# A change to a kernel

A Trainium2 kernel in raw Bass. Each change is traced through the code before it is run; then its result is given, and at the end why.

## The inputs

From the reference program:

~~~python
kernel_name = 'mk_seq_postln_d1_jaxref_r4_906d6c'
~~~

The reference program's inputs, by name, type and shape:

~~~text
L0_attn_x: float32 [8, 512, 256]
L0_attn_W_in: float32 [256, 768]
L0_attn_b_in: float32 [768]
L0_attn_short_w: float32 [768, 3]
L0_attn_short_b: float32 [768]
L0_attn_W1: float32 [3, 64]
L0_attn_b1: float32 [64]
L0_attn_f1: float32 [64]
L0_attn_W2: float32 [64, 64]
L0_attn_b2: float32 [64]
L0_attn_f2: float32 [64]
L0_attn_W3: float32 [64, 256]
L0_attn_b3: float32 [256]
L0_attn_filter_bias: float32 [256]
L0_attn_W_out: float32 [256, 256]
L0_attn_b_out: float32 [256]
L0_ffn_gate_w: float32 [16, 256]
L0_ffn_w1: float32 [16, 128, 256]
L0_ffn_w3: float32 [16, 128, 256]
L0_ffn_w2: float32 [16, 256, 128]
L0_ffn_sw1: float32 [128, 256]
L0_ffn_sw3: float32 [128, 256]
L0_ffn_sw2: float32 [256, 128]
~~~

## The kernel

This version passes the check below. Parts that the changes do not touch are left out, as marked.

~~~python
from contextlib import ExitStack
import numpy as np
import concourse.bass as bass
from concourse import mybir
F32 = mybir.dt.float32
F32R = mybir.dt.float32r
I32 = mybir.dt.int32
U32 = mybir.dt.uint32
ALU = mybir.AluOpType
ACT = mybir.ActivationFunctionType
AXX = mybir.AxisListType.X
P = 128
B, L, D = 8, 512, 256
TT = L // P
DC = D // P
UC = 3 * DC
NF = L // 2 // P
HF = 64
E, TOPK, HID = 16, 4, 128
PARTS = TOPK + 1
NTOK = B * L
ROW = D + 2
UNROLL = 8
AT_H, AT_A, AT_Y = 2, 4, 5
PAIRS = UNROLL // 2
RING = 2 * UNROLL
# ... lines 27 to 33 left out
TFULL = (CUTS[0] * L * TOPK - E * (P - 1)) // P // UNROLL
GTILE = [CUTS[1] * L * TOPK // P // UNROLL * UNROLL]
GTILE.append(NTILE - GTILE[0])
SPARE = NTILE - B * L * TOPK // P
REGION = B * L + P
NROWS = E * REGION + SPARE * P
SEG = NCLASS * E
W13, W2 = E * DC * 2 * HID, E * D
# ... lines 42 to 47 stand in the diff
PI2_HI, PI2_MID, PI2_LO = 6.28125, 0.0019350051879882812, 3.019916050561733e-07
PI_MAX = 3.1415925
def shape_constants():
    n = np.concatenate([np.arange(0, L, 2), np.arange(1, L, 2)])
# ... lines 52 to 83 left out
def after(eng, sem, value):
    if not isinstance(value, int) or value > 0:
        eng.wait_ge(sem, value)
# ... lines 87 to 90 left out
def build(nc, io, out):
    ctx = ExitStack()
    with ctx:
        def sb(name, shape, dt=F32):
            return ctx.enter_context(nc.sbuf_tensor(name, shape, dt))
        def sem(name):
            return ctx.enter_context(nc.semaphore(name))
        rows_d = nc.dram_tensor("expert_rows", [NROWS, ROW], F32, kind="Internal").ap()
        parts_d = nc.dram_tensor("token_parts", [NTOK * PARTS + NPAD, D], F32, kind="Internal").ap()
        w_out = sb("w_out", [P, DC, D])
# ... lines 101 to 106 stand in the diff
        fpar = sb("fpar", [HF, 4])
        bout = sb("bout", [P, D])
        ident = sb("ident", [P, P])
        tri = sb("tri", [P, P])
# ... lines 111 to 113 left out
        dest = sb("dest", [P, TT * TOPK], I32)
# ... lines 115 to 131 left out
        row = sb("row", [P, TT, TOPK, ROW])
        x1T = sb("x1T", [P, DC, L])
# ... lines 134 to 146 left out
        aT = sb("aT", [P, L])
# ... lines 148 to 168 left out
        tab_row = bout[0:1, 0:NTILE].bitcast(I32)
        tab_e = sb("tab_e", [1, 2 * AT_Y + NTILE + 2 * UNROLL], I32)
        pad_row = sb("pad_row", [1, E], I32)
# ... lines 172 to 180 stand in the diff
            w_in_lo = ab_("w_in_lo", [P, DC, 3 * D], F32R)
            xT_hi = ab_("xT_hi", [P, DC, L], F32R)
            xT = as_read("xT", [P, DC, L])
            xT_lo = ab_("xT_lo", [P, DC, L], F32R)
            spec = ab_("spec", [P, NF, 2, 2 * D])
            even = ab_("even", [P, NF, 2 * D])
            V = ab_("V", [P, 2, 2 * D])
# ... lines 188 to 218 stand in the diff
                             "ld_ffn", "ld_moe", "ld_route", "ld_dump"))
        ld_xT, ld_xhi, pool_xlo = sem("ld_xT"), sem("ld_xhi"), sem("pool_xlo")
        first_hi, first_lo = sem("first_hi"), sem("first_lo")
        ld_xtok = sem("ld_xtok")
        ln_bn, ln_mv, ln_var, ln_sd, ln_rstd, ln_nmr = (
            sem(n) for n in ("ln_bn", "ln_mv", "ln_var", "ln_sd", "ln_rstd", "ln_nmr"))
        k_mm, k_arg, k_sin, k_filt, k_fwd, k_even, k_sum, zeroed = (
            sem(n) for n in ("k_mm", "k_arg", "k_sin", "k_filt", "k_fwd", "k_even", "k_sum", "zeroed"))
        pe_u, pe_fwd, pe_y, pe_x1T, pe_gate, pe_h, pe_zT, pe_o, pe_sh, pe_rank = (
            sem(n) for n in ("pe_u", "pe_fwd", "pe_y", "pe_x1T", "pe_gate", "pe_h", "pe_zT", "pe_o",
                             "pe_sh", "pe_rank"))
        act_u, act_s, act_even, act_x1T, act_exp, act_silu, act_zT, act_x1, act_row = (
            sem(n) for n in ("act_u", "act_s", "act_even", "act_x1T", "act_exp", "act_silu", "act_zT", "act_x1", "act_row"))
        dve_V, dve_mul, dve_prod, dve_Y, dve_conv, dve_z, dve_y, dve_lg, dve_aT, dve_top, dve_r, dve_acc, dve_slot, dve_row = (
            sem(n) for n in ("dve_V", "dve_mul", "dve_prod", "dve_Y", "dve_conv", "dve_z", "dve_y", "dve_lg", "dve_aT", "dve_top",
# ... lines 234 to 240 stand in the diff
        t_xT, t_h, t_aT, t_y = (sem(n) for n in ("t_xT", "t_h", "t_aT", "t_y"))
# ... lines 242 to 248 stand in the diff
        end_mv, end_var, end_root, end_nmr = (sem(n) for n in ("end_mv", "end_var", "end_root", "end_nmr"))
        end_ld = [sem(f"end_ld{t}") for t in range(TT)]
        pe_sum, act_sum = sem("pe_sum"), sem("act_sum")
        ARG_N, TOP_N, SLOT_N = 7, 2 * TT + 4, 5
        TAB_AT = ((0, 3, 7, 11), (17, 22, 26, 30))
        ZEROED = 8 + UC
        BATCH_ROWS = 16 * TT * TOPK
# ... lines 256 to 288 left out
        def has_next(i):
            return not (isinstance(i, int) and i >= B - 1)
        def two_next(i):
            return not (isinstance(i, int) and i >= B - 2)
        def is_end(i):
            return isinstance(i, int) and i == B - 1
        def has_this(i):
            return not (isinstance(i, int) and i == B)
        def x1_bank(i, c):
            return c if is_end(i) else 6 + c
# ... lines 299 to 305 stand in the diff
                    turn(g, j, q, h, *b)
                    if b:
                        last(*b, 2 * j)
# ... lines 309 to 340 left out
        def _(sp):
# ... lines 342 to 371 left out
            def body(i, q, h):
# ... lines 373 to 376 left out
                if isinstance(i, int) and i == LAST_B + 1:
# ... lines 378 to 381 left out
                    for n in range(NPART):
                        sp.dma_start(w13_lo[:, n * PART:(n + 1) * PART].bitcast(F32).rearrange("p (e c n) -> p e c n", e=k, c=DC),
                                     io["w13"][n * k:(n + 1) * k].rearrange("e (c p) n -> p e c n", p=P)).then_inc(ld_w13[n], 16)
                    sp.wait_ge(pe_fwd, 2 * NF * B)
                    sp.wait_ge(dve_Y, 2 * NF * B)
                    sp.dma_start(w2_lo[:, :].bitcast(F32).rearrange("p (e d) -> p e d", e=E),
                                 io["w2"].rearrange("e h d -> h e d")).then_inc(ld_w2, 16)
                    table_row(0)
                if has_next(i):
                    sp.wait_ge(dve_r, 2 * (i + 1))
# ... lines 392 to 396 left out
            sp.wait_ge(scattered, BATCH_ROWS * CUTS[0])
            sp.wait_ge(tab_ready, 32)
            sp.wait_ge(dve_r, 2 * B)
            first_row, pad_at, calls = [], [], []
            def turn(g, j, q, h, *b):
                if not back(g, j, q, h, 0):
# ... lines 403 to 409 stand in the diff
                    first_row[:] = load_several(sp, tab_row[0:1, bass.ds(g * UNROLL, UNROLL)], UNROLL,
                                                f"row{len(calls)}", NROWS - P)
                after(sp, t_a, 2 * (g * PAIRS + j + 1) - RING)
                for u in (2 * j, 2 * j + 1):
                    sp.dma_start(xt[:, q * UNROLL + u, :], rows_d[bass.ds(first_row[u], P), :]).then_inc(ld_xt[q * UNROLL + u], 16)
                if isinstance(g, int) and 3 <= g < 3 + SPREAD:
# ... lines 416 to 459 left out
        def _(pool):
# ... lines 461 to 485 left out
            def body(i, q, h):
                if is0(i):
                    pool.dma_start(w13_hi[:, :].rearrange("p (e c n) -> p e c n", e=E, c=DC),
                                   io["w13"].rearrange("e (c p) n -> p e c n", p=P)).then_inc(ld_moe, 16)
                    pool.dma_start(w2_hi[:, :].rearrange("p (e d) -> p e d", e=E),
                                   io["w2"].rearrange("e h d -> h e d")).then_inc(ld_moe, 16)
# ... lines 492 to 499 left out
                if not is0(i):
                    pool.wait_ge(dve_slot, SLOT_N * i)
                    pool.wait_ge(dve_row, 3 * i)
                    late = isinstance(i, int) and i >= B - 1
# ... lines 504 to 506 left out
                    for n in range(TT * TOPK):
                        if late and n % TOPK == 0:
                            pool.wait_ge(act_row, TT * (i - 1) + n // TOPK + 1)
                        scatter(n, 1 - q, row_of(i - 1))
# ... lines 511 to 517 stand in the diff
                if pair:
                    _, v, q_, _, k = pair
                    pool.wait_ge(t_goes, k + 1)
                    pool.wait_ge(t_yc, k + 1)
                    pool.sem_inc(pool_seen, 1)
                    for u in (2 * v, 2 * v + 1):
                        pool.indirect_dma_start(
                            out=parts_d,
                            out_offset=bass.IndirectOffsetOnAxis(ap=goes[:, q_ * UNROLL + u:q_ * UNROLL + u + 1].bitcast(U32), axis=0),
                            in_=ty[:, u, :], in_offset=None
# ... lines 528 to 544 left out
        def _(pe_e):
            te_ = nc.tensor
            def forward(f, src, done, i=0):
                for s in range(2):
# ... lines 549 to 551 left out
                    for part in range(2):
                        for t in range(2):
                            mm = te_.matmul(ps[:, part * D:(part + 1) * D],
# ... lines 555 to 557 left out
            def project_u(i, pieces=range(UC)):
                for n in pieces:
# ... lines 560 to 570 left out
                    for c in range(DC):
                        for part, (w, x) in enumerate(((w_in_hi, xT_hi), (w_in_lo, xT_hi), (w_in_hi, xT_lo))):
                            mm = te_.matmul(bank[n % 2][:, :], w[:, c, m * P:(m + 1) * P], x[:, c, :],
                                            start=(c == 0 and part == 0), stop=(c == DC - 1 and part == 2))
                    mm.then_inc(pe_u, 1)
            def first_piece(m):
                for part, (w, x) in enumerate(((w_in_hi, xT_hi), (w_in_lo, xT_hi), (w_in_hi, xT_lo))):
                    pe_e.wait_ge(first_lo if part else first_hi, (2 + DC, DC, DC + 1)[part])
                    for c in range(DC):
                        mm = te_.matmul(bank[0][:, :], w[:, c, m * P:(m + 1) * P], x[:, c, :],
                                        start=(c + part == 0), stop=(c == DC - 1 and part == 2))
                mm.then_inc(pe_u, 1)
            def transpose_z(i):
# ... lines 584 to 587 left out
                for t in range(TT):
                    at = t // 2 + (t % 2) * 2 * P
                    for c in range(DC):
                        mm = te_.transpose(bank[zT_bank(i) + t // 2][:, (t % 2) * D + c * P:(t % 2) * D + (c + 1) * P],
# ... lines 592 to 594 left out
            def project_out(i):
                pe_e.wait_ge(dve_y, DC * (i + 1))
                for t in range(TT):
                    for c in range(DC):
                        mm = te_.matmul(bank[4 + t // 2][:, (t % 2) * D:(t % 2 + 1) * D],
                                        yx[:, c, t * P:(t + 1) * P], w_out[:, c, :],
                                        start=(c == 0), stop=(c == DC - 1))
                    if t % 2:
                        mm.then_inc(pe_o, 1)
            pe_e.wait_ge(ld_net, 16 * 3)
            te_.matmul(bank[4][0:HF, :], fw1, pe, start=True, stop=True).then_inc(k_mm, 1)
# ... lines 606 to 608 left out
            te_.matmul(bank[5][0:HF, :], fw2, h1T, start=True, stop=True).then_inc(k_mm, 1)
# ... lines 610 to 613 left out
            for t in range(TT):
                at = t // 2 + (t % 2) * 2 * P
                mm = te_.matmul(bank[2 + t // 2][:, (t % 2) * D:(t % 2 + 1) * D], h2T[:, at:at + 2 * P - 1:2],
                                fw3, start=True, stop=True)
                if t % 2:
                    mm.then_inc(k_mm, 1)
# ... lines 620 to 630 left out
            def body(i, q, h):
                if has_this(i):
                    pe_e.wait_ge(act_zT, 2 * (i + 1))
                    after(pe_e, dve_aT, i - 1)
                    for f in range(NF):
                        if is0(i):
                            pe_e.wait_ge(k_sum, 2 * (f + 1))
# ... lines 638 to 643 stand in the diff
                        gates(i)
                if has_this(i):
                    after(pe_e, dve_r, 2 * i)
                    for f in range(NF):
                        pe_e.wait_ge(dve_Y, 2 * (NF * i + f + 1))
                        for c in range(DC):
                            for s in range(2):
                                for part in range(2):
                                    mm = te_.matmul(bank[4 + c][:, s * 2 * P:(s + 1) * 2 * P],
                                                    Y[:, f, s, part * D + c * P:part * D + (c + 1) * P],
                                                    inv[:, part * NF + f, s * 2 * P:(s + 1) * 2 * P],
                                                    start=(f + s + part == 0), stop=(f == NF - 1 and s + part == 2))
                            if f == NF - 1:
                                mm.then_inc(pe_y, 1)
                if is_end(i):
                    ranks(i, 6)
                    project_out(i)
# ... lines 661 to 669 stand in the diff
                if has_next(i):
                    transpose_z(i + 1)
                if has_this(i) and not is_end(i):
                    project_out(i)
# ... lines 674 to 679 stand in the diff
                    pe_e.wait_ge(dve_acc, 2 * (i - 1))
                elif has_this(i):
                    pe_e.wait_ge(dve_V, 2 * NF * (i + 1))
                else:
                    pe_e.wait_ge(dve_slot, SLOT_N * (i - 1))
                for c in range(DC):
                    for t in range(TT):
                        mm = te_.transpose(bank[x1_bank(i, c)][:, t * P:(t + 1) * P],
                                           x1[1 - q][:, t, c * P:(c + 1) * P], ident[:, :])
                    mm.then_inc(pe_x1T, 1)
            def gates(i, to=0):
                pe_e.wait_ge(act_x1T, 2 * i)
                if has_next(i):
                    pe_e.wait_ge(act_u, UC * (i + 2))
                    after(pe_e, dve_acc, 2 * (i - 1))
                for t in range(TT):
                    for c in range(DC):
                        mm = te_.matmul(bank[to][:, t * E:(t + 1) * E], x1T[:, c, t * P:(t + 1) * P],
                                        gate[:, c, :], start=(c == 0), stop=(c == DC - 1))
                mm.then_inc(pe_gate, 1)
# ... lines 700 to 713 stand in the diff
            def ranks(i, to):
                pe_e.wait_ge(dve_top, TOP_N * i)
                if has_next(i):
                    pe_e.wait_ge(act_zT, 2 * (i + 2))
                for s in range(TT + 1):
                    at = TT - s
                    mm = te_.matmul(bank[to][:, 0:(TT + 1) * E], (ones if s else tri)[:, :],
                                    maskp[:, at:at + TT + 1, :].rearrange("p t e -> p (t e)"),
                                    start=(s == 0), stop=(s == TT))
                mm.then_inc(pe_rank, 1)
# ... lines 724 to 730 stand in the diff
                te_.matmul(ps, x_hi, w_lo, start=False, stop=False)
                return te_.matmul(ps, x_lo, w_hi, start=False, stop=last)
            expert, calls, summed = [], [], []
            def load_experts(g):
                calls.append(g)
                n = 2 * (PAIRS - AT_H + AT_Y)
                expert[:] = load_several(pe_e, tab_e[0:1, bass.ds(g * UNROLL, n)], n, f"expert{len(calls)}", E - 1)
            def turn(g, j, q, h, *b):
# ... lines 739 to 741 left out
                if pair:
                    _, v, _, _, k = pair
                    if isinstance(k, int) and k == 0:
                        pe_e.wait_ge(dve_slot, SLOT_N * B)
# ... lines 746 to 748 left out
                    for a in range(2):
                        mm = te_.transpose(bank[4 + v % 2][:, a * P:(a + 1) * P], ta[:, v % 2, a, :], ident[:, :])
                    mm.then_inc(t_aT, 1)
                pair = back(g, j, q, h, AT_H)
# ... lines 753 to 760 stand in the diff
                        for c in range(DC):
                            at = bass.ds(e * (DC * 2 * HID) + c * 2 * HID, 2 * HID)
                            mm = products((w13_hi[:, at], w13_lo[:, at]),
# ... lines 764 to 774 stand in the diff
                        for c in range(DC):
                            mm = te_.transpose(bank[j % 2][:, (a * DC + c) * P:(a * DC + c + 1) * P], xt[:, at, c * P:(c + 1) * P],
                                               ident[:, :])
                    mm.then_inc(t_xT, 1)
                pair = back(g, j, q, h, AT_Y)
                if pair:
                    _, v, _, _, k = pair
                    if isinstance(k, int) and k == 0:
                        pe_e.wait_ge(dve_acc, 2 * B)
                    pe_e.wait_ge(t_alo, k + 1)
                    for a in range(2):
                        at = bass.ds(expert[2 * j + a] * D, D)
                        mm = products((w2_hi[:, at], w2_lo[:, at]), (taT_hi[:, v % 2, a, :], taT_lo[:, v % 2, a, :]),
                                      bank[6 + v % 2][:, a * D:(a + 1) * D], True, True)
                    mm.then_inc(t_y, 1)
# ... lines 790 to 792 left out
            def sum_one(b, t):
# ... lines 794 to 802 left out
                for k in range(PARTS):
                    mm = te_.matmul(bank[4 + t // 2][:, 0:D], ident[:, :], part[k], start=(k == 0), stop=(k == PARTS - 1))
                mm.then_inc(pe_sum, 1)
# ... lines 806 to 814 left out
        def _(act):
            sc = nc.scalar
# ... lines 817 to 829 left out
            def short_conv(i, q):
                def first_tap(n):
# ... lines 832 to 840 left out
                    sc.activation(dst, up[n][:, 0:L], ACT.Identity, bias=s_b[:, m:m + 1],
                                  scale=tap(0, m)).then_inc(act_s, 1)
# ... lines 843 to 855 left out
            def x0_taps(i):
                after(act, dve_prod, 2 * NF * i)
                for n in range(VC, UC):
                    sc.activation(prodA[:, n - VC, :], up[n][:, 1:L + 1], ACT.Identity, scale=tap(1, ORDER[n])).then_inc(act_tap, 1)
                act.wait_ge(act_s, UC * (i + 1))
                for n in range(VC, UC):
                    act.wait_ge(act_tap, 2 * DC * i + n - VC + 1)
                    sc.activation(up[n][:, 2:], up[n][:, 2:], ACT.Identity, scale=tap(2, ORDER[n])).then_inc(act_tap, 1)
            def store_acc(i, q):
                act.wait_ge(dve_acc, 2 * (i + 1))
                sc.dma_start(parts_d[bass.ds(i * L * PARTS, L * PARTS), :].rearrange("(t p k) d -> p t k d", p=P, k=PARTS)[:, :, TOPK, :],
                             acc[:, :, :]).then_inc(stored[q], 16)
            def copy_zT(i):
                after(act, pe_fwd, 2 * NF * i)
                for h in range(2):
                    act.wait_ge(pe_zT, 2 * i + h + 1)
                    sc.copy(zt[:, 2 * h:2 * h + 2, :].rearrange("p t d -> p (t d)"), bank[zT_bank(i) + h][:, :]).then_inc(act_zT, 1)
            def copy_even(n, f, src, done):
                act.wait_ge(src, 2 * (NF * n + f) + 1)
                after(act, dve_V, 2 * (NF * (n - 1) + f + 1))
                sc.copy(even[:, f, :], bank[SUMS[f][0]][:, :]).then_inc(done, 1)
# ... lines 877 to 881 left out
            def body(i, q, h):
                if has_this(i):
                    copy_even(i, 0, pe_fwd, act_even)
                if not is0(i):
                    act.wait_ge(ln_nmr, i)
                    after(act, dve_acc, 2 * (i - 2))
                    for t in range(TT):
                        sc.activation(x1[1 - q][:, t, :], r[:, t, :], ACT.Identity, bias=nmr[:, t:t + 1],
                                      scale=rstd[:, t:t + 1]).then_inc(act_x1, 1)
                if has_this(i):
                    copy_even(i, 1, pe_fwd, act_even)
                if has_this(i) and not (is0(i) or is1(i)):
# ... lines 894 to 920 stand in the diff
                    fill_rows(i - 1, 1 - q)
# ... lines 922 to 936 stand in the diff
            def turn(g, j, q, h, *b):
                pair = back(g, j, q, h, AT_A)
                if pair:
                    _, v, _, _, k = pair
                    act.wait_ge(t_aT, k + 1)
                    sc.copy(taT_hi[:, v % 2, :, :].rearrange("p a t -> p (a t)"), bank[4 + v % 2][:, 0:2 * P]).then_inc(t_ahi, 1)
                pair = back(g, j, q, h, AT_H)
                if pair:
                    _, v, _, _, k = pair
                    act.wait_ge(t_h, k + 1)
                    sc.activation(tsl[:, v % 2, :, :], bank[2 + v % 2][:, :].rearrange("p (a n) -> p a n", a=2)[:, :, 0:HID],
                                  ACT.Silu).then_inc(t_sl, 1)
                if b and j == 1:
                    copy_sum(b[0], b[1], 1)
                pair = back(g, j, q, h, 0)
                if pair:
# ... lines 953 to 958 stand in the diff
                    sc.copy(goes[:, at:at + 2], xt[:, at:at + 2, D + 1].bitcast(I32)).then_inc(t_goes, 1)
                pair = back(g, j, q, h, AT_Y)
                if pair:
                    g_, v, _, _, k = pair
                    act.wait_ge(t_y, k + 1)
                    for u in (2 * v, 2 * v + 1):
                        after(act, res_out[u], 16 * g_)
                    sc.copy(ty[:, 2 * v:2 * v + 2, :].rearrange("p a d -> p (a d)"), bank[6 + v % 2][:, :]).then_inc(t_yc, 1)
            def copy_sum(b, q, t):
                act.wait_ge(pe_sum, pe_sums(b, t))
                sc.copy(s1[q][:, t, :], bank[4 + t // 2][:, 0:D]).then_inc(act_sum, 1)
            def finish(b, q, h, half):
# ... lines 971 to 973 left out
                for t in range(half * END_HALF, (half + 1) * END_HALF):
                    sc.activation(ob[q][:, t, :], s1[q][:, t, :], ACT.Identity, bias=nmr[:, t:t + 1],
                                  scale=rstd[:, t:t + 1]).then_inc(act_x1, 1)
            def store(b, q):
                act.wait_ge(act_x1, TT * (B + b + 1))
                sc.dma_start(out[bass.ds(b, 1)].rearrange("o (t p) d -> p (o t) d", p=P), ob[q]).then_inc(stored[q], 16)
# ... lines 980 to 988 left out
            def end():
# ... lines 990 to 997 left out
                for n in range(END_HALF):
                    sc.activation(ob[q][:, n, :], s1[q][:, n, :], ACT.Identity, bias=nmr[:, n:n + 1],
                                  scale=rstd[:, n:n + 1]).then_inc(act_x1, 1)
# ... lines 1001 to 1004 left out
                sc.activation(ob[q][:, t, :], s1[q][:, t, :], ACT.Identity, bias=nmr[:, t:t + 1],
                              scale=rstd[:, t:t + 1]).then_inc(act_x1, 1)
            tiles(act, turn, 2, None, last, end)
        @block.vector
        def _(dve):
# ... lines 1010 to 1097 left out
            def product(i, f):
# ... lines 1099 to 1107 left out
                ve.tensor_tensor(prodA[:, :, :], V[:, :, :], spec[:, f, :, :], ALU.mult).then_inc(dve_mul, 1)
                ve.tensor_tensor(split(prodB[:, :, :]), split(V[:, :, :]), split(spec[:, f, :, :])[:, :, ::-1, :],
                                 ALU.mult).then_inc(dve_mul, 1)
# ... lines 1111 to 1118 left out
            def body(i, q, h):
# ... lines 1120 to 1128 left out
                if is_end(i):
                    top(i)
                if has_this(i):
                    after(dve, pe_o, 2 * i)
                    for c in range(DC):
                        dve.wait_ge(pe_y, DC * i + c + 1)
                        dve.wait_ge(pool_conv, 2 * DC * (i + 1))
                        ve.scalar_tensor_tensor(yx[:, c, :].rearrange("p (m s) -> p m s", s=2),
                                                bank[4 + c][:, :].rearrange("p (s m) -> p m s", s=2), f_bias[:, c:c + 1],
                                                x0[q][:, c, :].rearrange("p (m s) -> p m s", s=2),
# ... lines 1139 to 1168 stand in the diff
                    top(i)
                    gated(i)
                residual(i)
                if not is0(i):
                    add_shared(i, q, h)
                norm_scales(i)
                if not is0(i):
                    slots(i, q, h, 6)
                    end_rows(i - 1)
            def low13(n):
                if n % (PART // LOW) == 0:
                    dve.wait_ge(ld_w13[n // (PART // LOW)], 16)
                at = slice(n * LOW, (n + 1) * LOW)
                ve.tensor_tensor(w13_lo[:, at], w13_lo[:, at].bitcast(F32), w13_hi[:, at].bitcast(F32),
                                 ALU.subtract).then_inc(lo_made, 1)
            def low2(n):
                if n == 0:
                    dve.wait_ge(ld_w2, 16)
                at = slice(n * LOW, (n + 1) * LOW)
                ve.tensor_tensor(w2_lo[:, at], w2_lo[:, at].bitcast(F32), w2_hi[:, at].bitcast(F32),
                                 ALU.subtract).then_inc(lo_made, 1)
            def logits(i, at=0):
                lgt = bank[at][:, 0:TT * E].rearrange("p (t e) -> p t e", e=E)
                dve.wait_ge(pe_gate, i)
                ve.tensor_reduce(out=lmax[:, :], in_=lgt, axis=AXX, op=ALU.max).then_inc(dve_lg, 1)
                dve.wait_ge(dve_lg, 2 * i - 1)
                ve.tensor_tensor(lg[:, :, :], lgt, lmax[:, :].unsqueeze(2).broadcast_to([P, TT, E]),
                                 ALU.subtract).then_inc(dve_lg, 1)
            def top(i):
                n0 = TOP_N * (i - 1)
                dve.wait_ge(act_exp, i)
                dve.sem_inc(dve_seen, 1)
                for t in range(TT):
                    ve.max(m8[:, t, :], ex[:, t, :]).then_inc(dve_top, 1)
                dve.wait_ge(dve_top, n0 + TT)
                ve.tensor_reduce(out=den[:, :], in_=m8[:, :, 0:TOPK], axis=AXX, op=ALU.add).then_inc(dve_top, 1)
                for t in range(TT):
                    ve.max_index(i8[:, t, :], m8[:, t, :], ex[:, t, :]).then_inc(dve_top, 1)
                dve.wait_ge(dve_top, n0 + 2 * TT + 1)
                ve.reciprocal(rden[:, :], den[:, :]).then_inc(dve_top, 1)
                ve.tensor_tensor(onehot[:, :, :, :],
                                 eidx[:, :].unsqueeze(1).unsqueeze(1).broadcast_to([P, TT, TOPK, E]),
                                 i8[:, :, 0:TOPK].unsqueeze(3).broadcast_to([P, TT, TOPK, E]),
                                 ALU.is_equal).then_inc(dve_top, 1)
                dve.wait_ge(dve_top, n0 + 2 * TT + 3)
                after(dve, pe_rank, i - 1)
                ve.tensor_reduce(out=maskp[:, TT:2 * TT, :], in_=onehot[:, :, :, :].rearrange("p t k e -> p t e k"),
# ... lines 1216 to 1222 stand in the diff
                    dve.wait_ge(pe_sh, 2 * (i - 1) + a + 1)
                    ve.tensor_tensor(acc[:, 2 * a:2 * a + 2, :], bank[at + a][:, :].rearrange("p (t d) -> p t d", d=D),
                                     x1[1 - q][:, 2 * a:2 * a + 2, :], ALU.add).then_inc(dve_acc, 1)
            def slots(i, q, h, at):
                n0 = SLOT_N * (i - 1)
                rank = bank[at][:, 0:(TT + 1) * E].rearrange("p (t e) -> p t e", e=E)
                dve.wait_ge(pe_rank, i)
                ve.tensor_tensor(slot_e[:, :, :], rank[:, 0:TT, :], base[:, :].unsqueeze(1).broadcast_to([P, TT, E]),
                                 ALU.add).then_inc(dve_slot, 1)
                dve.wait_ge(dve_slot, n0 + 1)
                ve.tensor_tensor(base[:, :], base[:, :], rank[:, TT, :], ALU.add).then_inc(dve_slot, 1)
                ve.tensor_tensor(onehot[:, :, :, :], onehot[:, :, :, :],
                                 slot_e[:, :, :].unsqueeze(2).broadcast_to([P, TT, TOPK, E]), ALU.mult).then_inc(dve_slot, 1)
                dve.wait_ge(dve_slot, n0 + 3)
                ve.tensor_reduce(out=slot_f[:, :], in_=onehot[:, :, :, :].rearrange("p t k e -> p (t k) e"),
                                 axis=AXX, op=ALU.add).then_inc(dve_slot, 1)
                dve.wait_ge(dve_slot, n0 + 4)
                ve.tensor_copy(slot[1 - q][:, :], slot_f[:, :]).then_inc(dve_slot, 1)
                if not isinstance(i, int) and q == 0:
                    ve.tensor_copy(cuts[:, 0:2, :], cuts[:, 2:3, :].broadcast_to([P, 2, E])).then_inc(cut_made, 1)
                    dve.wait_ge(cut_made, 2 * h - 3)
                    dve.wait_ge(dve_slot, n0 + 2)
# ... lines 1245 to 1247 left out
            def residual(i):
                after(dve, act_x1, TT * i)
                dve.wait_ge(pool_xb, i + 1)
                for a in range(2):
                    dve.wait_ge(pe_o, 2 * i + a + 1)
                    ve.tensor_tensor(r[:, 2 * a:2 * a + 2, :].rearrange("p t d -> p (t d)"), bank[4 + a][:, :],
                                     xtok[:, 2 * a:2 * a + 2, :].rearrange("p t d -> p (t d)"), ALU.add).then_inc(dve_r, 1)
                dve.wait_ge(dve_r, 2 * (i + 1))
                for t in range(TT):
                    norm_stats(r, t)
# ... lines 1258 to 1264 stand in the diff
                               ).then_inc(dve_row, 1)
                dve.wait_ge(dve_row, 3 * i + 2)
                ve.tensor_scalar(dest[:, :], dest[:, :], L * PARTS, None, ALU.add).then_inc(dve_row, 1)
            def table(g, parts=range(4)):
# ... lines 1269 to 1304 left out
            def turn(g, j, q, h, *b):
# ... lines 1306 to 1315 left out
                if pair:
                    _, v, q_, _, k = pair
                    dve.wait_ge(t_sl, k + 1)
                    for a in range(2):
                        ve.scalar_tensor_tensor(ta[:, v % 2, a, :], bank[2 + v % 2][:, (2 * a + 1) * HID:(2 * a + 2) * HID],
                                                xt[:, q_ * UNROLL + 2 * v + a, D:D + 1], tsl[:, v % 2, a, :],
                                                ALU.mult, ALU.mult).then_inc(t_a, 1)
                pair = back(g, j, q, h, 0)
                if pair:
                    _, v, _, _, k = pair
                    dve.wait_ge(t_xhi, k + 1)
# ... lines 1327 to 1332 stand in the diff
                else:
                    dve.wait_ge(ld_last[t], 16 * (b + 1))
                dve.wait_ge(act_x1, TT * (B + b - 1))
                n = dve_adds(b, t)
                dst, src = s1[q][:, t, :], yb_end[t] if is_last(b) else yb[t]
                fifth = acc[:, t, :] if is_last(b) else src[:, TOPK * D:PARTS * D]
                ve.tensor_tensor(src[:, 0:2 * D], src[:, 0:2 * D], src[:, 2 * D:4 * D], ALU.add).then_inc(f_add, 1)
                dve.wait_ge(f_add, n + 1)
                ve.tensor_tensor(dst, src[:, 0:D], src[:, D:2 * D], ALU.add).then_inc(f_add, 1)
# ... lines 1342 to 1348 left out
            def norm_end(b):
                dve.wait_ge(f_root, b + 1)
                ve.scalar_tensor_tensor(nmr[:, :], msum[:, :], -0.5, rstd[:, :], ALU.mult, ALU.mult).then_inc(ln_nmr, 1)
            def half_var(half):
# ... lines 1353 to 1359 left out
                ve.tensor_tensor(mdiff[:, at], mdiff[:, at], mdiff[:, at], ALU.mult).then_inc(end_mv, 1)
                dve.wait_ge(end_mv, n + 3)
                ve.tensor_scalar(var[:, at], var[:, at], 1.0 / D, EPS, ALU.mult, ALU.add).then_inc(end_mv, 1)
                dve.wait_ge(end_mv, n + 5)
                ve.scalar_tensor_tensor(var[:, at], mdiff[:, at], 0.25, var[:, at], ALU.mult, ALU.add).then_inc(end_var, 1)
            def half_end(half):
                at = slice(half * END_HALF, (half + 1) * END_HALF)
                dve.wait_ge(end_root, half + 1)
                ve.scalar_tensor_tensor(nmr[:, at], msum[:, at], -0.5, rstd[:, at], ALU.mult, ALU.mult).then_inc(end_nmr, 1)
# ... lines 1369 to 1429 left out
~~~

## The check

Each version is built for the chip and then run in the instruction-level simulator with its race detector on. The run must end, and the outputs must be finite and agree with the reference within bounds. A version can fail by a data race, a semaphore race, a deadlock, NaN or inf, wrong values, a read of memory that it has not written, or a refusal by the build. The simulator fills memory that was never written with NaN and refuses most reads of bytes that still belong to an earlier tile.

## Change 1, to the kernel above

~~~diff
--- before.py
+++ after.py
@@ -42,6 +42,10 @@
 NPART = 4
 PART = W13 // NPART
 LOW = 1024
+PIECE = 512
+LOW_BANKS = (0, 1, 5, 4, 5, 0, 1, 4)
+GAP = 48
+LOW_PE = W13 - len(LOW_BANKS) * PIECE
 NPAD = (E + SPARE) * P
 EPS = 1e-5
 ROUND = 1.5 * 2.0 ** 23
@@ -101,6 +105,10 @@
         gate = sb("gate", [P, DC, E])
         sw13 = sb("sw13", [P, DC, 2 * HID])
         sw2 = sb("sw2", [P, D])
+        def as_read(name, shape, dt=F32):
+            with nc.sbuf_tensor(name, shape, dt) as place:
+                return place
+        end_parts = as_read("end_parts", [P, TT * TOPK * D])
         w13_hi = sb("w13_hi", [P, W13], F32R)
         w2_hi = sb("w2_hi", [P, W2], F32R)
         chan = sb("chan", [P, 5 * UC + DC])
@@ -172,9 +180,6 @@
         with ExitStack() as half:
             def ab_(name, shape, dt=F32):
                 return half.enter_context(nc.sbuf_tensor(name, shape, dt))
-            def as_read(name, shape):
-                with nc.sbuf_tensor(name, shape, F32) as place:
-                    return place
             up = [ab_(f"up{q}", [P, L + 2]) for q in range(UC)]
             w_in_hi = ab_("w_in_hi", [P, DC, 3 * D], F32R)
             w_in = as_read("w_in", [P, DC, 3 * D])
@@ -188,31 +193,36 @@
             x1c = ab_("x1c", [P, DC, L])
             vc = ab_("vc", [P, DC, L])
             zt = ab_("zt", [P, TT, D])
+            x0 = [ab_("x0_0", [P, DC, L])]
+            row_end = ab_("row_end", [P, TT * TOPK * (ROW - D)])
             prodA = ab_("prodA", [P, 2, 2 * D])
             prodB = ab_("prodB", [P, 2, 2 * D])
-            x0 = [ab_(f"x0_{q}", [P, DC, L]) for q in range(2)]
+            x0.append(ab_("x0_1", [P, DC, L]))
             Y = ab_("Y", [P, NF, 2, 2 * D])
             mats = ab_("mats", [P, TT + 2 * NF, L])
             fwd, inv = mats[:, 0:TT, :], mats[:, TT:, :]
             yx = ab_("yx", [P, DC, L])
         w13_lo = sb("w13_lo", [P, W13], F32R)
         w2_lo = sb("w2_lo", [P, W2], F32R)
-        xt = sb("xt", [P, RING, ROW])
+        gap = sb("gap", [P, GAP])
+        row_last = sb("row_last", [P, TT, TOPK, ROW])
         goes = sb("goes", [P, RING], I32)
+        aT_last = as_read("aT_last", [P, L])
         ty = sb("ty", [P, UNROLL, D])
         ta = sb("ta", [P, 2, 2, HID])
+        minus = as_read("minus", [P, P], F32R)
         tsl = sb("tsl", [P, 2, 2, HID])
         xtT_hi = sb("xtT_hi", [P, 2, 2, DC, P], F32R)
         xtT_lo = sb("xtT_lo", [P, 2, 2, DC, P], F32R)
         taT_hi = sb("taT_hi", [P, 2, 2, P], F32R)
         taT_lo = sb("taT_lo", [P, 2, 2, P], F32R)
-        row_last = sb("row_last", [P, TT, TOPK, ROW])
+        xt = sb("xt", [P, RING, ROW])
         later = row_last[:, :, :, :].rearrange("p t k r -> p (t k r)")
         ob = [later[:, 0:TT * D].rearrange("p (t d) -> p t d", d=D), xtok[:, :, :]]
         more_parts = later[:, TT * D:(TT + PARTS) * D]
         yb = [early[:, t * PARTS * D:(t + 1) * PARTS * D] for t in range(TT - 1)] + [more_parts]
         s1 = [r, x1[0]]
-        yb_end = [w13_hi[:, t * TOPK * D:(t + 1) * TOPK * D].bitcast(F32) for t in range(TT)]
+        yb_end = [end_parts[:, t * TOPK * D:(t + 1) * TOPK * D] for t in range(TT)]
         bank = [ctx.enter_context(nc.psum_tensor(f"bank{q}", [P, 512], F32)) for q in range(8)]
         ld_net, ld_net2, ld_decay, ld_ident, ld_win, ld_chan, ld_fwd, ld_inv, ld_out, ld_ffn, ld_moe, ld_route, ld_dump = (
             sem(n) for n in ("ld_net", "ld_net2", "ld_decay", "ld_ident", "ld_win", "ld_chan", "ld_fwd", "ld_inv", "ld_out",
@@ -234,7 +244,7 @@
                              "dve_r", "dve_acc", "dve_slot", "dve_row"))
         pool_xb, pool_conv, pool_seen, dve_seen = (sem(n) for n in ("pool_xb", "pool_conv", "pool_seen", "dve_seen"))
         act_tap = sem("act_tap")
-        scattered = sem("scattered")
+        scattered, scattered_last = sem("scattered"), sem("scattered_last")
         stored = [sem(f"stored{q}") for q in range(2)]
         cut_made, tabled, padded, tab_made, tab_ready = sem("cut_made"), sem("tabled"), sem("padded"), sem("tab_made"), sem("tab_ready")
         ld_xt = [sem(f"ld_xt{q}") for q in range(RING)]
@@ -242,7 +252,7 @@
         t_xhi, t_xlo, t_sl, t_a, t_ahi, t_alo, t_yc, t_goes = (
             sem(n) for n in ("t_xhi", "t_xlo", "t_sl", "t_a", "t_ahi", "t_alo", "t_yc", "t_goes"))
         ld_w13 = [sem(f"ld_w13_{n}") for n in range(NPART)]
-        ld_w2, lo_made = sem("ld_w2"), sem("lo_made")
+        ld_w2, lo_made, minus_made, pe_low, act_low = (sem(n) for n in ("ld_w2", "lo_made", "minus_made", "pe_low", "act_low"))
         res_out = [sem(f"res_out{u}") for u in range(UNROLL)]
         ld_last = [sem(f"ld_last{t}") for t in range(TT)]
         f_add, f_root, f_ob, end_stored = (sem(n) for n in ("f_add", "f_root", "f_ob", "end_stored"))
@@ -299,7 +309,15 @@
         def zT_bank(i):
             return 4 if is0(i) else 6
         def row_of(i):
-            return row_last if isinstance(i, int) and i == B - 1 else row
+            return row_last if isinstance(i, int) and i == B - 2 else row
+        def rows_gone(i):
+            return BATCH_ROWS * (B - 2 if is_end(i) else i)
+        def aT_of(i):
+            return aT_last if is_end(i) else aT
+        def h_bank(i):
+            return 6 if is_end(i) else 2
+        def piece(n):
+            return slice(LOW_PE + n * PIECE, LOW_PE + (n + 1) * PIECE)
         def tiles(eng, turn, first, between=None, last=None, end=None):
             def group(g, q, h, *b):
                 for j in range(PAIRS):
@@ -403,7 +421,8 @@
                     return
                 if j == 0:
                     if isinstance(g, int) and g == TFULL:
-                        sp.wait_ge(scattered, BATCH_ROWS * B)
+                        sp.wait_ge(scattered, BATCH_ROWS * (B - 1))
+                        sp.wait_ge(scattered_last, BATCH_ROWS)
                         sp.wait_ge(padded, 16 * E)
                         sp.wait_ge(tab_ready, 64)
                     calls.append(g)
@@ -511,7 +530,7 @@
             def scatter(n, q, src):
                 pool.indirect_dma_start(
                     out=rows_d, out_offset=bass.IndirectOffsetOnAxis(ap=slot[q][:, n:n + 1], axis=0),
-                    in_=src[:, n // TOPK, n % TOPK, :], in_offset=None).then_inc(scattered, 16)
+                    in_=src[:, n // TOPK, n % TOPK, :], in_offset=None).then_inc(scattered_last if src is row_last else scattered, 16)
             batches(pool, body, 3, B - 3)
             def turn(g, j, q, h, *b):
                 pair = back(g, j, q, h, AT_Y)
@@ -638,6 +657,12 @@
                         forward(f, zt, pe_fwd, i)
                 if has_next(i):
                     project_u(i + 1)
+                if not has_this(i):
+                    pe_e.wait_ge(ld_moe, 32)
+                    pe_e.wait_ge(minus_made, 1)
+                    pe_e.wait_ge(dve_r, 2 * B)
+                    for n in range(3):
+                        low_piece(n)
                 if not is0(i):
                     transpose_x1(i, q)
                     if is_end(i):
@@ -661,9 +686,17 @@
                     shared_in(i)
                 elif not has_this(i):
                     gates(i, 4)
-                    shared_out(i - 1)
                     shared_in(i)
+                    pe_e.wait_ge(act_low, 3)
                     ranks(i, 5)
+                    low_piece(3)
+                    pe_e.wait_ge(dve_slot, SLOT_N * (i - 1) + 2)
+                    low_piece(4)
+                    pe_e.wait_ge(dve_aT, i)
+                    shared_out(i - 1, 6)
+                    for n in range(5, len(LOW_BANKS)):
+                        pe_e.wait_ge(act_low, (1, 2, 4)[n - 5])
+                        low_piece(n)
                 elif not is0(i):
                     gates(i)
                     shared_in(i)
@@ -674,6 +707,11 @@
                 if not is0(i) and has_next(i):
                     shared_out(i)
                     ranks(i, 6)
+            def low_piece(n):
+                at = piece(n)
+                pe_e.wait_ge(ld_w13[at.start // PART], 16)
+                te_.matmul(bank[LOW_BANKS[n]][:, :], ident[:, :], w13_lo[:, at].bitcast(F32), start=True, stop=False)
+                te_.matmul(bank[LOW_BANKS[n]][:, :], minus[:, :], w13_hi[:, at], start=False, stop=True).then_inc(pe_low, 1)
             def transpose_x1(i, q):
                 pe_e.wait_ge(act_x1, TT * i)
                 if is_end(i):
@@ -700,14 +738,14 @@
             def shared_in(i):
                 for n in range(2):
                     for c in range(DC):
-                        mm = te_.matmul(bank[2 + n][:, :], sw13[:, c, n * HID:(n + 1) * HID], x1T[:, c, :],
+                        mm = te_.matmul(bank[h_bank(i - 1) + n][:, :], sw13[:, c, n * HID:(n + 1) * HID], x1T[:, c, :],
                                         start=(c == 0), stop=(c == DC - 1))
                 mm.then_inc(pe_h, 1)
             def shared_out(i, to=0):
                 pe_e.wait_ge(dve_aT, i)
                 pe_e.wait_ge(dve_lg, 2 * i)
                 for t in range(TT):
-                    mm = te_.matmul(bank[to + t // 2][:, (t % 2) * D:(t % 2 + 1) * D], aT[:, t * P:(t + 1) * P],
+                    mm = te_.matmul(bank[to + t // 2][:, (t % 2) * D:(t % 2 + 1) * D], aT_of(i - 1)[:, t * P:(t + 1) * P],
                                     sw2[:, :], start=True, stop=True)
                     if t % 2:
                         mm.then_inc(pe_sh, 1)
@@ -724,7 +762,6 @@
             batches(pe_e, body)
             pe_e.wait_ge(ld_moe, 32)
             pe_e.wait_ge(tab_ready, 32)
-            pe_e.wait_ge(dve_acc, 2 * (B - 1))
             def products(parts, x, ps, first, last):
                 (x_hi, x_lo), (w_hi, w_lo) = x, parts
                 te_.matmul(ps, x_hi, w_hi, start=first, stop=False)
@@ -753,8 +790,8 @@
                 if pair:
                     _, v, _, _, k = pair
                     if isinstance(k, int) and k == 0:
-                        shared_out(B, 6)
-                        pe_e.wait_ge(lo_made, (W13 + W2) // LOW)
+                        pe_e.wait_ge(lo_made, (LOW_PE + W2) // LOW)
+                        pe_e.wait_ge(act_low, len(LOW_BANKS))
                     pe_e.wait_ge(t_xlo, k + 1)
                     for a in range(2):
                         e = expert[2 * (j - AT_H + AT_Y) + a]
@@ -764,11 +801,16 @@
                                           (xtT_hi[:, v % 2, a, c, :], xtT_lo[:, v % 2, a, c, :]),
                                           bank[2 + v % 2][:, a * 2 * HID:(a + 1) * 2 * HID], c == 0, c == DC - 1)
                     mm.then_inc(t_h, 1)
+                    if isinstance(k, int) and k == 0:
+                        pe_e.wait_ge(dve_acc, 2 * (B - 1))
+                        shared_out(B, 6)
                 if b and j == 1:
                     pe_e.wait_ge(t_alo, back(g, j, q, h, AT_Y)[4] + 1)
                     sum_one(b[0], 1)
                 pair = back(g, j, q, h, 0)
                 if pair:
+                    if isinstance(g, int) and g == 0 and j < 2:
+                        pe_e.wait_ge(act_low, 6 + j)
                     for a in range(2):
                         at = q * UNROLL + 2 * j + a
                         pe_e.wait_ge(ld_xt[at], 16 * (h + 1))
@@ -894,27 +936,31 @@
                     store_acc(i - 2, q)
                 if has_next(i):
                     short_conv(i + 1, 1 - q)
-                if not has_this(i):
-                    fill_rows(i - 2, q, range(1, 2))
                 if not is0(i):
                     for c in range(DC):
                         act.wait_ge(pe_x1T, 2 * (i - 1) + c + 1)
                         sc.copy(x1T[:, c, :], bank[x1_bank(i, c)][:, :]).then_inc(act_x1T, 1)
                 if not has_this(i):
-                    silu(i - 2)
-                    fill_rows(i - 2, q, range(2, 3))
+                    copy_low(range(3))
                 if has_next(i):
                     x0_taps(i + 1)
                 if not is0(i):
                     act.wait_ge(dve_lg, 2 * i)
                     sc.activation(ex[:, :, :], lg[:, :, :], ACT.Exp).then_inc(act_exp, 1)
+                if is_end(i):
+                    act.wait_ge(pe_fwd, 2 * NF * B)
+                    act.wait_ge(dve_z, DC * B)
+                    act.wait_ge(dve_y, DC * (B - 1))
+                    fill_rows(i - 1, 1 - q)
+                    act.wait_ge(dve_y, DC * B)
+                    sc.activation(minus[:, :], ident[:, :], ACT.Identity, scale=-1.0).then_inc(minus_made, 1)
                 if not has_this(i):
-                    fill_rows(i - 2, q, range(3, TT))
-                    fill_rows(i - 1, 1 - q)
+                    silu(i - 2)
                 if not is0(i) and not is_end(i):
                     silu(i - 1)
                 if not has_this(i):
-                    store_acc(i - 2, q)
+                    fill_rows(i - 1, 1 - q)
+                    copy_low(range(3, len(LOW_BANKS)))
                 if has_next(i):
                     copy_zT(i + 1)
                 if not is0(i) and has_next(i):
@@ -922,15 +968,18 @@
                 if has_this(i):
                     act.wait_ge(ln_var, i + 1)
                     sc.activation(sd[:, :], var[:, :], ACT.Sqrt).then_inc(ln_sd, 1)
-                if is_end(i):
-                    fill_rows(i - 1, 1 - q, range(1))
             def silu(i):
                 act.wait_ge(pe_h, i + 1)
-                after(act, pe_sh, 2 * i)
-                sc.activation(aT[:, :], bank[2][:, :], ACT.Silu).then_inc(act_silu, 1)
+                if not is_end(i):
+                    after(act, pe_sh, 2 * i)
+                sc.activation(aT_of(i)[:, :], bank[h_bank(i)][:, :], ACT.Silu).then_inc(act_silu, 1)
+            def copy_low(pieces):
+                for n in pieces:
+                    act.wait_ge(pe_low, n + 1)
+                    sc.copy(w13_lo[:, piece(n)], bank[LOW_BANKS[n]][:, :]).then_inc(act_low, 1)
             def fill_rows(i, q, ts=range(TT)):
                 if row_of(i) is row:
-                    after(act, scattered, BATCH_ROWS * i)
+                    after(act, scattered, rows_gone(i))
                 for t in ts:
                     sc.copy(row_of(i)[:, t, :, 0:D], x1[q][:, t:t + 1, :].broadcast_to([P, TOPK, D])).then_inc(act_row, 1)
             batches(act, body)
@@ -953,6 +1002,8 @@
                     g_, v, _, _, k = pair
                     act.wait_ge(t_xT, k + 1)
                     sc.copy(xtT_hi[:, v % 2, :, :, :].rearrange("p a c t -> p (a c t)"), bank[v % 2][:, :]).then_inc(t_xhi, 1)
+                    if isinstance(k, int) and k == 1:
+                        store_acc(B - 2, (B - 2) % 2)
                     for u in (2 * v, 2 * v + 1):
                         after(act, res_out[u], 16 * (g_ - 1))
                     at = q * UNROLL + 2 * v
@@ -1139,30 +1190,26 @@
                                                 ALU.add, ALU.mult).then_inc(dve_y, 1)
                 if is_end(i):
                     slots(i, q, h, 6)
+                    end_rows(i - 1)
                     residual(i)
-                    end_rows(i - 1)
                     norm_scales(i)
                     dve.wait_ge(cut_made, 5)
                     table(0)
                     dve.wait_ge(ld_moe, 32)
                     low13(0)
-                    low13(1)
                     return
                 if not has_this(i):
+                    logits(i, 4)
+                    low13(1)
+                    top(i)
                     gated(i - 1)
-                    low13(2)
-                    logits(i, 4)
-                    low13(3)
-                    top(i)
-                    add_shared(i - 1, 1 - q, h - 1 if q == 0 else h)
                     slots(i, q, h, 5)
                     end_rows(i - 1)
-                    for n in range(4, W13 // LOW):
+                    gated(i)
+                    for n in range(2, LOW_PE // LOW):
                         low13(n)
-                    gated(i)
                     for n in range(W2 // LOW):
                         low2(n)
-                    add_shared(i, q, h, 6)
                     return
                 if not is0(i):
                     logits(i)
@@ -1216,7 +1263,7 @@
                                  axis=AXX, op=ALU.add).then_inc(dve_top, 1)
             def gated(i):
                 dve.wait_ge(act_silu, i)
-                ve.tensor_tensor(aT[:, :], bank[3][:, :], aT[:, :], ALU.mult).then_inc(dve_aT, 1)
+                ve.tensor_tensor(aT_of(i - 1)[:, :], bank[h_bank(i - 1) + 1][:, :], aT_of(i - 1)[:, :], ALU.mult).then_inc(dve_aT, 1)
             def add_shared(i, q, h, at=0):
                 after(dve, stored[q], 16 * h)
                 for a in range(2):
@@ -1258,7 +1305,7 @@
                 norm_var(i)
             def end_rows(i):
                 if row_of(i) is row:
-                    after(dve, scattered, BATCH_ROWS * i)
+                    after(dve, scattered, rows_gone(i))
                 ve.tensor_tensor(row_of(i)[:, :, :, D], m8[:, :, 0:TOPK], rden[:, :].unsqueeze(2).broadcast_to([P, TT, TOPK]),
                                  ALU.mult).then_inc(dve_row, 1)
                 ve.tensor_copy(row_of(i)[:, :, :, D + 1].bitcast(I32), dest[:, :].rearrange("p (t k) -> p t k", k=TOPK)
@@ -1327,6 +1374,9 @@
                     ve.tensor_tensor(xtT_lo[:, v % 2, :, :, :].rearrange("p a c t -> p (a c t)"), bank[v % 2][:, :],
                                      xtT_hi[:, v % 2, :, :, :].rearrange("p a c t -> p (a c t)").bitcast(F32), ALU.subtract
                                      ).then_inc(t_xlo, 1)
+                    if isinstance(k, int) and k in (0, 2):
+                        b = B - 1 + k // 2
+                        add_shared(b, b % 2, b // 2, 6)
             def sum_parts(b, q, t):
                 if is_last(b):
                     dve.wait_ge(end_ld[t], 16)
~~~

### Trace

1. Inventory, in diff order.
 - Constants: PIECE 512, `LOW_BANKS`, `GAP`, `LOW_PE`.
 - `as_read` moves out; `end_parts` is placed under `w13_hi`.
 - The half region gains `row_end`, and `x0_1` moves after prodB.
 - Upper region: `gap`, `row_last`, `aT_last` (under `ty`) and `minus` (under `tsl`); `xt` goes last.
 - `yb_end` uses `end_parts`.
 - New semaphores: scattered_last, minus_made, pe_low, act_low.
 - `row_of`, `rows_gone`, `aT_of`, `h_bank` and `piece` are new or changed.
 - SP waits on both scatter counts; Pool splits the increment.
 - PE gains eight low pieces, and shared_out moves.
 - ACT gains copy_low and `minus`; fills and silu move.
 - DVE reorders body 7 and body 8; both last add_shared calls move to turns 0 and 2.

2. Counts. W13 = 16·2·256 = 8192, so LOW_PE = 4096. DVE runs low13(0), (1), (2), (3) and four low2: 8 increments. PE waits `(LOW_PE + W2) // LOW` = 8. Pieces 0-3 start at 4096..5632 and wait ld_w13[2]; pieces 4-7 wait ld_w13[3]. The counts agree.

3. Layout, bytes per partition from the start of the half region. Each `up` is 2056, or 2080 if padded to 32.
 - Padded: w_in_hi 12480, spec 32960, V 45248, x1c 49344, vc 53440, zt 57536, x0_0 61632, row_end 65728-65856, prodA 65856, prodB 69952, x0_1 74048, Y 78144, mats 86336, yx 102720-106816.
 - After it: w13_lo 0, w2_lo 32768, gap 49152, row_last 49344-65856, goes 65856, ty and aT_last 65920, ta 74112, tsl and minus 76160, xtT_hi 78208, xt 90496-107008.
 - So row_last covers exactly x1c, vc, zt, x0_0 and row_end. aT_last lies in prodA and minus in x0_1. Growth is small, so no total is formed.

4. Is row_last written while its old tenants are read? ACT fills it in body 7 after `pe_fwd` 32 (zt), `dve_z` 16 (x1c, vc) and `dve_y` 14 (x0_0 of batch 6). `minus` follows `dve_y` 16, after batch 7's read of x0_1. DVE's end_rows(6) follows its wait for `pe_y` 16, which PE raises after forward(7) and after its own waits for `dve_z` 16 and `dve_y` 14. These overlays are ordered.

5. Operands. `low_piece` adds ident·w13 in F32 and minus·w13_hi in F32R, start on the first and stop on the second, 512 columns, one bank. The result is w13 − hi, and ACT rounds it into w13_lo after pe_low. TensorE and ScalarE are allowed these memories, and `minus` has its minus_made wait.

6. Banks on PE in body 8.
 - Pieces 0,1,2 use banks 0,1,5 after dve_r 16, so bank 5's residual read is done.
 - gates uses bank 4. shared_in uses banks 6 and 7 after act_x1T 16, so ACT's copies out of them are complete.
 - ranks in bank 5 follows act_low 3.
 - Piece 3 in bank 4 follows ranks' dve_top 96, after logits.
 - Piece 4 in bank 5 waits dve_slot 37, covering both rank reads.
 - shared_out(7,6) waits dve_aT 8, after silu(7) and gated(8) read banks 6 and 7.
 - Pieces 5,6,7 wait act_low 1,2,4, matching banks 0,1,4.
 - The first turns wait act_low 6 and 7 for banks 0 and 1; k=0 of AT_H waits 8.
 No collision is found.

7. Deadlock? ACT body 8 does x1T copies, low 0-2, exp, silu(6), silu(7), fill, low 3-7. PE supplies pieces 0-2 before the transposes, then gates and shared_in before `act_low` 3. DVE does logits, top, gated(7), slots(8), end_rows(7), gated(8); ranks precedes PE's wait for dve_aT 8. At turn 0 DVE runs add_shared(7) on pe_sh 14, already issued. PE's k=0 of AT_H waits dve_acc 14, then runs shared_out(8). At turn 2 add_shared(8) waits stored[0] 64, from store_acc(6) issued at k=1. No cycle.

8. aT_last against ty: ty's first write waits t_y 1, after shared_out(8) on PE, whose matmuls complete in order. minus against tsl: PE's low pieces complete before ACT passes pe_low 8. Both close.

9. Scatter counts. `row` now carries batches 0-5 and 7, row_last batch 6. `rows_gone(7)` = 6·BATCH_ROWS covers batches 0-5 before row is refilled. SP's final waits are 7·BATCH_ROWS and one BATCH_ROWS on scattered_last: correct. Pool's act_row wait for batch 6 starts at 25, and ACT's fills stay in batch order.

10. Which waits vanished with the row swap? Before, end_rows(6) in body 7 ran `after(dve, scattered, BATCH_ROWS * 6)`, as did ACT's fill_rows(6). Now `if row_of(i) is row` is false for 6, so neither waits. What else leaned on it? `slots` writes `slot[1 - q]`. At i=8, q=0, that is slot[1]. Batch 5's scatters, issued in Pool body 6 (q=0) by `scatter(n, 1 - q, ...)`, read slot[1] as their offsets.

11. The general pattern: slots(i) overwrites the slot of batch i-3, and end_rows(i-2) supplied `scattered >= (i-2)·BATCH_ROWS`. For i=7, end_rows(5) gives 5·BATCH_ROWS, covering batch 4. For i=8 six batches are needed, and DVE's last printed scatter wait is still five. DVE's new wait for six stands in end_rows(7), printed after `slots(i, q, h, 5)`.

12. Can another edge close it? ACT's wait for six is in fill_rows(7), after silu(6) and silu(7). DVE before slots(8) needs act_exp 8 and act_silu 7, both earlier on ACT. PE's ranks needs act_low 3, also earlier. pool_xb 8 is raised in Pool body 6 before batch 5's scatters are issued, so it proves nothing of them, and issue of a DMA is not completion; the Trainium skill's DMA page gives the full completion semaphore as the ordering an author has. It does not say when an indirect DMA's offsets are consumed. Pool lines 504-506, DVE lines 1120-1128 and table's body are left out, so a wait there cannot be judged.

13. Weighing. Values, banks, overlays and counts hold as printed. The one open edge is DVE's slot[1] copy at i=8 against batch 5's indirect DMAs, whose completion wait was removed with the row exchange. In time the scatters probably finish first, so values would stay right, but an ordering checker would see two unordered accesses. The forecast is a data race on slot[1], with considerable doubt from the hidden lines and the offset-read model.

Verdict before the run: it fails with a data race (chance of passing: 50 in 100).

### Result

The version failed with a data race.

~~~text
RaceCondition: Single-core race (core 0)
WRITE(slot1) without proper synchronization with prior op READ(slot1) that updates scattered to 1296, but this WRITE only waited on scattered >= 1280.
Prior Instruction I-1559 :  PL DMACopy out=[dt.float32@expert_rows_set:[[258, 69632], [1, 258]]] in=[dt.float32@row_set:[[4128, 128], [1, 258]], dt.uint32@slot1_set:[[16, 128], [1, 1]], R[Pool_last_index_1557]] queue=qPoolDynamic mode=Copy oob_is_err=True cce_op=AluOpType.bypass single_packet=False ant_dge_precooked=False  update:S[scattered]+=16
Current Instruction I-8724 : DVE TensorCopy wait:S[dve_slot]>=39 out=[dt.uint32@slot1_set:[[16, 128], [1, 16]]] in=[dt.float32@slot_f_set:[[16, 128], [1, 16]]]  update:S[dve_slot]++1
~~~

## Trying a fix

Steps 10 and 11 found this fault: the DVE TensorCopy to slot1 is `slots(8)`, dve_slot 39 is 35 + 4, 1280 is five batches of 256, and the Pool read raising scattered to 1296 is batch 5's first scatter. The copy needs 1536, six batches.

~~~diff
--- before.py
+++ after.py
@@ -1204,4 +1204,5 @@
                     top(i)
                     gated(i - 1)
+                    dve.wait_ge(scattered, BATCH_ROWS * (B - 2))
                     slots(i, q, h, 5)
                     end_rows(i - 1)
~~~

The wait for 1536 counts batches 0 to 5, so all reads of slot[1] are over. Batch 6 raises scattered_last, and batch 7's scatters need the later dve_slot 40, so no uncounted increment races. Batch 5's scatters depend only on earlier DVE work, hence no cycle. The slot[0] copy at i=7 is covered by end_rows(5). The remaining risk is a hidden second fault in the tile phase, whose code is partly left out. Chance of passing: 82 in 100.

The patched version passed the check.

The run shows that six batches are enough for the check and that the check finds no second fault behind the first; the patched version was not run on a chip. It is a cure. It gives up the overlap of batch 5's scatters with the first four instructions of `slots(8)`; a wait before its `ve.tensor_copy(slot[1 - q][:, :], slot_f[:, :])` would keep it. "Depend only on earlier DVE work" is too narrow: ACT's `fill_rows(5)` writes `row` too, also earlier.

## Why change 1 failed

The rule comes from the message: a write to an offset table must wait until the indirect DMAs that read it have completed. Before the change, `end_rows(6)` used `row`, so its `after(dve, scattered, BATCH_ROWS * i)` held the Vector engine in body 7 until batches 0 to 5 were scattered, ahead of `slots(8)`.

Chip: not run. The Trainium skill's DMA page makes the completion semaphore the author's ordering; harm is unclear.

The trace in hindsight. The forecast was right. Steps 10 and 11 decided it, and they hold: they name `slot[1]`, batch 5's scatters, the wait lost with `end_rows(6)`, and five batches where six are needed. One item of step 1 is false: `x0_1` already stood after prodB, and it is `x0_0` that moves, to before `row_end` and prodA; step 3 lays both out correctly, so the verdict does not rest on it. Step 12 left two doubts: the hidden lines, and when the offsets are consumed. The result settles both for the checker: no hidden wait covers that scatter, and the read counts as open until `scattered` rises. It does not settle when a chip reads the offsets. The patched version's pass bears out step 13 on values, banks, overlays and counts, as far as the check tests them. That the failing version's values would stay right was a guess, and the run, which reports only the race, does not test it.

To carry over. When a change moves a batch to another buffer and thereby skips a conditional semaphore wait, list every other buffer which that wait protected, such as the offset table of the same indirect DMAs, and recount the last wait before each is overwritten.
